# A change to a kernel

A Trainium2 kernel in raw Bass. Each change is traced through the code before it is run; then its result is given, and at the end why.

## The inputs

From the reference program:

~~~python
kernel_name = 'mk_early_fusion_embed_d1_tok_img512_r4_51fb14'
~~~

The reference program's inputs, by name, type and shape:

~~~text
x: float32 [64, 3, 196, 196]
x_txt: int32 [64, 32]
L0_tok_W: float32 [128, 588]
L0_tok_b: float32 [128]
L0_tok_token: float32 [1, 128]
L0_tok_pos: float32 [197, 128]
L0_txt_emb2: float32 [25000, 128]
L0_txt_emb3: float32 [25000, 128]
L0_txt_emb4: float32 [25000, 128]
L0_attn_w: float32 [511]
L0_attn_uv_w: float32 [128, 640]
L0_attn_o_w: float32 [256, 128]
L0_attn_gamma: float32 [2, 128]
L0_attn_beta: float32 [2, 128]
L0_attn_g: float32 []
L0_attn_res_scale: float32 [128]
L0_ffn_gate_w: float32 [8, 128]
L0_ffn_gate_b: float32 [8]
L0_ffn_sw1: float32 [2, 512, 128]
L0_ffn_sb1: float32 [2, 512]
L0_ffn_sw2: float32 [2, 128, 512]
L0_ffn_sb2: float32 [2, 128]
L0_ffn_rw1: float32 [8, 512, 128]
L0_ffn_rb1: float32 [8, 512]
L0_ffn_rw2: float32 [8, 128, 512]
L0_ffn_rb2: float32 [8, 128]
~~~

## The kernel

This version passes the check below. Parts that the changes do not touch are left out, as marked.

~~~python
from collections import namedtuple
from contextlib import ExitStack
import numpy as np
import concourse.bass as bass
from concourse import mybir
FP32 = mybir.dt.float32
FP16 = mybir.dt.float16
I32 = mybir.dt.int32
U32 = mybir.dt.uint32
ALU = mybir.AluOpType
ACT = mybir.ActivationFunctionType
AXX = mybir.AxisListType.X
P = 128
IMGS, CHANNELS, SIDE, GRID = 64, 3, 196, 14
PATCHES = GRID * GRID
PATCH_DIM = CHANNELS * (SIDE // GRID) ** 2
TEXT = 32
SEQ = 1 + PATCHES + TEXT
CHUNKS = ((0, 117), (117, 112))
assert CHUNKS[1][0] + CHUNKS[1][1] == SEQ
PAIRS = IMGS // 2
PAIR_SEQ = 2 * SEQ
PAIR_PATCHES = 2 * PATCHES
NCH = 2 * IMGS
KP, KN = 126, 4
KREST = PATCH_DIM - KP * KN
HID = 128
E_GAU = 256
VOCAB, BASE = 25000, 257
EXPERTS, SHARED, F = 8, 2, 512
NF = F // P
ALL_EXPERTS = EXPERTS + SHARED
W2_AT = ALL_EXPERTS * F
SHARED_W2 = SHARED * F
BLOCK_SLICES = 4
WBLOCK = BLOCK_SLICES * P
SHARED_BLOCKS = 2 * SHARED * NF // BLOCK_SLICES
AGAIN, AGAIN_AT = 6, 18
WBLOCKS = 2 * ALL_EXPERTS * NF // BLOCK_SLICES
TOKENS = IMGS * SEQ
TILE = 256
TILE_CH = TILE // P
TILES = (2 * TOKENS + EXPERTS * (TILE - 1)) // TILE
WORDS = -(-TILES // 4)
# ... lines 45 to 51 stand in the diff
REGION = TOKENS + TILE
ROW_BUFS = 4
GROUP = 2 * len(CHUNKS) * 2
GROUPS = PAIRS // 2
SPARE = EXPERTS * REGION
SLOT_ROWS = SPARE + TILE
UNUSED = float(1 << 20)
EPS = 1e-5
TINY = 1e-30
Done = namedtuple("Done", "t_out r_out centred exps tagged again_out scattered ws_done top_kept slots_up mid_ready sil t_ready routed lg_read w_late b2_up")
class Own:
    def __init__(self, eng, sem, start=0):
        self.eng, self.sem, self.n = eng, sem, start
    def did(self, instruction):
        instruction.then_inc(self.sem, 1)
        self.n = self.n + 1
    def wait(self):
        self.eng.wait_ge(self.sem, self.n)
def settle(eng):
    eng.nop(nofuse=True)
def pair_loop(eng, step, lo, hi):
    for i in range(lo, hi):
        step(i, i % 2)
def build(nc, xmain, xrest, tokw_main, tokw_rest, txt, tokb, token, pos, emb2, emb3, emb4,
          w_rel, uv_w, o_w, gamma, beta, g, res, gate_w, gate_b, ffn_w, ffn_b1, shared_b2, routed_b2, out):
    x2t_dram = nc.dram_tensor("x2t_dram", [PAIRS, P, PAIR_SEQ], FP32).ap()
    x2r_dram = nc.dram_tensor("x2r_dram", [PAIRS, P, 4, ROW], FP32).ap()
    slots_dram = nc.dram_tensor("slots_dram", [SLOT_ROWS, ROW], FP32).ap()
    y_dram = nc.dram_tensor("y_dram", [2 * TOKENS, HID], FP32).ap()
    with ExitStack() as keep:
        def sbuf(name, shape, dt=FP32):
            return keep.enter_context(nc.sbuf_tensor(name, shape, dt))
        bank = [keep.enter_context(nc.psum_tensor(f"bank{b}", [P, 512], FP32)) for b in range(8)]
        acc = sbuf("acc", [P, NCH, HID])
        w_shared = [sbuf(f"w_shared_{h}", [P, 2 * SHARED * F], FP16) for h in ("hi", "lo")]
        w_routed = [[sbuf(f"w_part{part}_{h}", [P, EXPERTS * P], FP16) for part in range(2 * NF)] for h in ("hi", "lo")]
        b1 = sbuf("b1", [P, ALL_EXPERTS * NF])
        ident = sbuf("ident", [P, P])
        top8 = sbuf("top8", [P, NCH, 8])
        slot_2nd = sbuf("slot_2nd", [P, NCH], U32)
        tag_2nd = sbuf("tag_2nd", [P, NCH, 2])
        region_at = sbuf("region_at", [P, EXPERTS])
        next_at = sbuf("next_at", [P, EXPERTS])
        ones = sbuf("ones", [P, P], FP16)
        b2 = sbuf("b2", [P, B2_COLS], FP16)
        shared_col = sbuf("shared_col", [P, SHARED])
        x_cols = sbuf("x_cols", [P, 2, 2, PAIR_SEQ], FP16)
        row_bufs = sbuf("row_bufs", [P, ROW_BUFS, 4, ROW])
        slot_1st = sbuf("slot_1st", [P, 2, GROUP], U32)
        attend, done = embed_and_attend(
            nc, keep, bank, acc, w_shared, w_routed, b1, ident, top8, slot_2nd, tag_2nd, region_at, next_at, ones, b2, shared_col, x_cols, row_bufs, slot_1st,
            xmain, xrest, tokw_main, tokw_rest, txt, tokb, token, pos, emb2, emb3, emb4, w_rel, uv_w, o_w, gamma, beta, g, res,
            gate_w, gate_b, ffn_w, ffn_b1, shared_b2, routed_b2, x2t_dram, x2r_dram, slots_dram)
        experts = experts_and_combine(
            nc, keep, done, bank, acc, w_shared, w_routed, b1, ident, top8, slot_2nd, tag_2nd, region_at, next_at, ones, b2, shared_col, x_cols,
            row_bufs, x2t_dram, x2r_dram, slots_dram, y_dram, out)
        block = keep.enter_context(nc.Block())
        @block.sync
        def _(sp):
            attend["sync"](sp, experts["sync_between"])
            experts["sync"](sp)
        @block.gpsimd
        def _(pool):
            attend["gpsimd"](pool)
            experts["gpsimd"](pool)
        @block.vector
        def _(dve):
            attend["vector"](dve, experts["vector_between"])
            experts["vector"](dve)
        @block.scalar
        def _(act):
            attend["scalar"](act, experts["scalar_between"])
            experts["scalar"](act)
        @block.tensor
        def _(pe):
            attend["tensor"](pe, experts["tensor_between"])
            experts["tensor"](pe)
def embed_and_attend(nc, keep, bank, acc, w_shared, w_routed, b1, ident, top8, slot_2nd, tag_2nd, region_at, next_at, ones, b2, shared_col,
                     x_cols, row_bufs, slot_1st, xmain, xrest, tokw_main, tokw_rest, txt, tokb, token, pos, emb2, emb3, emb4,
                     w_rel, uv_w, o_w, gamma, beta, g, res, gate_w, gate_b, ffn_w, ffn_b1, shared_b2, routed_b2,
                     x2t_dram, x2r_dram, slots_dram):
    with ExitStack() as ctx:
# ... lines 134 to 247 left out
        def block_in_dram(i):
# ... lines 249 to 252 left out
            first = SHARED + half * BLOCK_SLICES
            at = part // NF * W2_AT + first * F
# ... lines 255 to 272 left out
        def sync(sp, between):
# ... lines 274 to 292 left out
            for c, (at, n) in enumerate(CHUNKS):
# ... lines 294 to 296 left out
            for n, row in enumerate((0, B2_LO)):
# ... lines 298 to 331 left out
        def gpsimd(pool):
# ... lines 333 to 337 left out
            for c, (at, _) in enumerate(CHUNKS):
# ... lines 339 to 357 left out
            def gather_text(grp):
# ... lines 359 to 365 left out
                for n, table in enumerate((emb2, emb3)):
# ... lines 367 to 373 left out
            def sum_text(grp):
# ... lines 375 to 377 left out
                pool.tensor_tensor(esum[:, :], emb[:, 0, :], emb[:, 1, :], ALU.add).then_inc(esum1, 1)
                pool.wait_ge(esum1, grp + 1)
                pool.tensor_tensor(esum[:, :], esum[:, :], emb[:, 2, :], ALU.add).then_inc(esum_ready, 1)
# ... lines 381 to 384 left out
            def scatter_rows(b, g, buf):
# ... lines 386 to 388 left out
                for c in range(4):
                    m = CHUNKS[c % 2][1]
# ... lines 391 to 395 left out
            def scatter_again(k, half):
                pool.wait_ge(tagged, k + 1)
                for c in (2 * half, 2 * half + 1):
                    m = CHUNKS[c % 2][1]
# ... lines 400 to 403 left out
            def sum_biases(n):
                if n > 0:
                    pool.wait_ge(b2_up, n)
                if n == 0:
                    pool.wait_ge(b2_loaded, 64)
                    pool.tensor_tensor(shared_col[:, 0:1], shared_col[:, 0:1], shared_col[:, 1:2], ALU.add).then_inc(b2_up, 1)
# ... lines 410 to 415 left out
                elif n == 4:
                    pool.tensor_tensor(b2[:, :], b2[:, :], b2_low[:, :], ALU.add).then_inc(b2_up, 1)
# ... lines 418 to 462 left out
        def vector(dve, between):
# ... lines 464 to 469 left out
            own.did(dve.scalar_tensor_tensor(out=hsh[:, 0, :], in0=tsh[:, 1, :], scalar=float(BASE),
                                             in1=tsh[:, 0, :], op0=ALU.mult, op1=ALU.add))
            for n in (1, 2):
                own.wait()
                own.did(dve.scalar_tensor_tensor(out=hsh[:, n, :], in0=tsh[:, n + 1, :],
                                                 scalar=float(pow(BASE, n + 1, VOCAB)),
                                                 in1=hsh[:, n - 1, :], op0=ALU.mult, op1=ALU.add))
# ... lines 477 to 483 left out
            own.did(dve.scalar_tensor_tensor(out=hsh[:, :, :], in0=hq[:, :, :], scalar=-float(VOCAB),
                                             in1=hsh[:, :, :], op0=ALU.mult, op1=ALU.add))
# ... lines 486 to 488 left out
            own.did(dve.tensor_tensor(hsh[:, :, :], hsh[:, :, :], hq[:, :, :], ALU.add))
# ... lines 490 to 497 left out
            own.did(dve.tensor_tensor(tokbt[:, 1:2], tokbt[:, 1:2], posb[:, 0:1], ALU.add))
            own.did(dve.tensor_scalar(posb[:, 1:1 + PATCHES], posb[:, 1:1 + PATCHES], tokbt[:, 0:1], None, ALU.add))
# ... lines 500 to 514 left out
            def assemble(n, parity):
# ... lines 516 to 518 left out
                dve.tensor_tensor(hT[:, parity, :, 1:1 + PATCHES],
                                  tokb_bank[:, 0:PAIR_PATCHES].rearrange("p (i n) -> p i n", i=2),
                                  posb[:, 1:1 + PATCHES].rearrange("p (o n) -> p o n", o=1)
                                  .to_broadcast([P, 2, PATCHES]), ALU.add).then_inc(hT_ready, 1)
# ... lines 523 to 544 left out
            def front_variance(n):
                dve.wait_ge(mv_ready, n + 1)
                dve.tensor_scalar(var[:, 0, :], mv[:, :, 1], EPS, None, ALU.add).then_inc(var_ready, 1)
                dve.tensor_scalar(var[:, 1, :], mv[:, :, 1], float(HID), TINY, ALU.mult, ALU.add).then_inc(var_ready, 1)
# ... lines 549 to 556 left out
            def residual(n, parity):
# ... lines 558 to 562 left out
                dve.tensor_tensor(part, part, hn[:, parity], ALU.add).then_inc(residual_ready, 1)
            def scores(i, img):
                dve.wait_ge(qk_done, 2 * i + img + 1)
                dve.tensor_tensor(sc[:, img], av_bank[img][:, 0:PAIR_SEQ].rearrange("p (c n) -> p c n", c=2),
                                  rel[:, :, :], ALU.add).then_inc(t_done, 1)
# ... lines 568 to 580 left out
            def middle(i):
# ... lines 582 to 584 left out
                dve.tensor_tensor(part, o_bank[:, :].rearrange("p (c d) -> p c d", c=4), part,
                                  ALU.add).then_inc(mid_ready, 1)
                dve.wait_ge(mid_ready, i + 1)
                norm_stats(i, lambda c: acc[:, bass.ds(4 * i + c, 1), :], stats2, mv2, bn_mid, mv2_ready)
            def mid_variance(i):
# ... lines 590 to 592 left out
                dve.tensor_scalar(var2[:, :], mv2[:, :, 1], EPS, None, ALU.add).then_inc(var2_ready, 1)
# ... lines 594 to 599 left out
            def top(b, parity):
# ... lines 601 to 603 left out
                dve.tensor_tensor(lgs[:, :, :], tokb_bank[:, LOGITS_AT:LOGITS_AT + 4 * EXPERTS].rearrange("p (c e) -> p c e", c=4),
                                  gateb[:, :].rearrange("p (o e) -> p o e", o=1).to_broadcast([P, 4, EXPERTS]),
                                  ALU.add).then_inc(lg_read, 1)
# ... lines 607 to 614 left out
            def choose(g):
# ... lines 616 to 625 left out
                dve.tensor_tensor(both[:, :, :], hot[:, :, 0, :], hot[:, :, 1, :], ALU.add).then_inc(both_up, 1)
            def slots(g, half, used):
# ... lines 628 to 632 left out
                dve.tensor_tensor(place[:, :, :], cols[:, 0:GROUP, :],
                                  next_at[:, :].rearrange("p (o e) -> p o e", o=1).to_broadcast([P, GROUP, EXPERTS]),
                                  ALU.add).then_inc(routed, 1)
                dve.wait_ge(routed, 3 * g + 1)
                dve.tensor_tensor(next_at[:, :], cols[:, GROUP, :], next_at[:, :], ALU.add).then_inc(routed, 1)
# ... lines 638 to 843 left out
        def tensor(pe, between):
# ... lines 845 to 862 left out
            def to_rows(n, parity, grp):
# ... lines 864 to 867 left out
                for img in range(2):
                    for c, (at, rows) in enumerate(CHUNKS):
# ... lines 870 to 873 left out
            def to_columns(src, done):
                for img in range(2):
                    for c, (at, rows) in enumerate(CHUNKS):
# ... lines 877 to 888 left out
            def logits(b, parity):
# ... lines 890 to 895 left out
                for img in range(2):
                    for c, (at, rows) in enumerate(CHUNKS):
# ... lines 898 to 904 left out
            def rank(g):
# ... lines 906 to 910 left out
                for c in range(GROUP):
                    rows = CHUNKS[c % 2][1]
# ... lines 913 to 915 left out
                for c in range(GROUP):
                    rows = CHUNKS[c % 2][1]
                    last = pe.matmul(cols[:, c, :], until[0:rows, :], both[0:rows, c, :], start=False, stop=c == GROUP - 1)
                last.then_inc(placed, 1)
            def uv(i, parity, r):
# ... lines 921 to 928 left out
                if r < 3:
                    at = 2 * E_GAU if r == 0 else (r - 1) * P
                    for n, (w, x) in enumerate(parts):
                        last = pe.matmul(dst[:, 0:PAIR_SEQ], uvw16[:, w, at:at + P], xnT[:, parity, x, :],
                                         start=n == 0, stop=n == 2)
                else:
                    for c, (at, rows) in enumerate(CHUNKS):
                        at += (r - 3) * SEQ
                        for n, (w, x) in enumerate(parts):
# ... lines 938 to 940 left out
            def qk(i, img):
# ... lines 942 to 944 left out
                for c, (at, rows) in enumerate(CHUNKS):
# ... lines 946 to 949 left out
            def av(i, img):
                pe.wait_ge(kern_ready, 2 * i + img + 1)
                pe.wait_ge(sil, 5 * i + 5)
                for e in range(2):
                    for c, (at, rows) in enumerate(CHUNKS):
# ... lines 955 to 958 left out
            def project(i, img):
# ... lines 960 to 962 left out
                for c, (at, rows) in enumerate(CHUNKS):
# ... lines 964 to 1032 left out
class SharedExperts:
    NG = SHARED * NF
    NJ = NG // 2
    def __init__(self, nc, keep, tag, first, count, flip, up_bank, down_bank, acc, w_shared, b1, out_bias, ident, x_cols, gel, hid, y_cols,
                 x2t_dram, before=None, after=None):
        def sem(name):
            return keep.enter_context(nc.semaphore(f"{name}_{tag}"))
        self.first, self.count, self.flip, self.acc, self.x2t_dram = first, count, flip, acc, x2t_dram
        (self.w_hi, self.w_lo), self.b1, self.out_bias, self.ident = w_shared, b1, out_bias, ident
        self.x_cols, self.gel, self.hid, self.y_cols = x_cols, gel, hid, y_cols
        self.up_bank, self.down_bank, self.before = up_bank, down_bank, before
        self.after = after
# ... lines 1045 to 1051 left out
    def up_dst(self, k, f):
        lead = self.before is not None and isinstance(k, int) and k == 0
        return self.up_bank[f % 3 if lead else f % 4][:, 0:PAIR_SEQ]
    def up_free(self, pe, k, f):
        if self.before is not None and isinstance(k, int) and k < 2 and f < (3 if k == 0 else 4):
            if k == 0:
                pe.wait_ge(self.before.sil, 5 * PAIRS)
            else:
                pe.wait_ge(self.gel_ready, self.NG)
                pe.wait_ge(self.before.mid_ready, PAIRS)
        elif self.before is not None and isinstance(k, int) and k == 0:
# ... lines 1063 to 1065 left out
    def load(self, eng, k, parity):
        if not (isinstance(k, int) and k < 2):
            eng.wait_ge(self.up_done, self.NG * (k - 1))
        eng.dma_start(self.x_cols[:, parity].bitcast(FP32).rearrange("p h n -> p (h n)"), self.x2t_dram[self.first + k]
# ... lines 1070 to 1106 left out
        at = self.span(img)
# ... lines 1108 to 1120 left out
        at = self.span(img)
        act.activation(self.y_cols[:, at], self.result(k, img)[:, at], ACT.Identity, bias=self.out_bias).then_inc(self.y_copied, 1)
    def turn(self, pe, k, img=None):
        pe.wait_ge(self.y_copied, self.past + k + 1 + (img or 0))
        dst = self.result(k, img)
        for i in range(2) if img is None else (img,):
            for c, (at, n) in enumerate(CHUNKS):
# ... lines 1128 to 1130 left out
    def accumulate(self, dve, k, img=None):
        dve.wait_ge(self.turned, self.past + k + 1 + (img or 0))
        at, n = (0, 4) if img is None else (2 * img, 2)
        first = 4 * (self.first + k) + at
        part = self.acc[:, first:first + n, :]
        dve.tensor_tensor(part, part, self.result(k, img)[:, at * HID:(at + n) * HID].rearrange("p (c d) -> p c d", c=n),
                          ALU.add).then_inc(self.acc_done, 1)
def experts_and_combine(nc, keep, done, bank, acc, w_shared, w_routed, b1, ident, top8, slot_2nd, tag_2nd, region_at, next_at, ones, b2, shared_col,
                        x_cols, row_bufs, x2t_dram, x2r_dram, slots_dram, y_dram, out):
    LAG = 2
    ROWS_BUFS, TILE_BUFS, Y_BUFS, Y_TILES = 4, 8, 5, 8
    assert TILES <= NCH
    with ExitStack() as ctx:
        def sb(name, shape, dt=FP32):
            return ctx.enter_context(nc.sbuf_tensor(name, shape, dt))
        def sem(name):
            return keep.enter_context(nc.semaphore(name))
        gel_all = sb("gel_all", [P, 2 * NF * TILE])
        hid_all = sb("hid_all", [P, 2 * 2 * SharedExperts.NG * PAIR_SEQ], FP16)
        scratch = sb("scratch", [P, Y_BUFS * 1024])
        tile_no = sb("tile_no", [P, TILES])
        fill = sb("fill", [P, TILE_CH, ROW])
        totals = sb("totals", [P, EXPERTS])
        zeros = sb("zeros", [P, EXPERTS])
        weight_1st = sb("weight_1st", [P, NCH])
        tiles_i = sb("tiles_i", [P, EXPERTS], I32)
        tiles_f = sb("tiles_f", [P, EXPERTS])
        ends = sb("ends", [P, EXPERTS])
        jump = sb("jump", [P, EXPERTS])
        fill_at = sb("fill_at", [P, EXPERTS], I32)
        tile_e = sb("tile_e", [P, 2 + 4 * WORDS])
        word_f = sb("word_f", [P, WORDS])
        experts_word = sb("experts_word", [P, WORDS], I32)
        base_f = sb("base_f", [P, TILES])
        tile_base = sb("tile_base", [P, TILES], I32)
        expd = scratch[:, 0:1024].rearrange("p (c e) -> p c e", e=8)
        place = scratch[:, 1024:2048].rearrange("p (c e) -> p c e", e=EXPERTS)
        picked = scratch[:, 2048:3072].rearrange("p (c e) -> p c e", e=EXPERTS)
        y = scratch[:, :].rearrange("p (b i c w) -> p b i c w", b=Y_BUFS, i=2, c=2)
        rows_s = row_bufs
        gel_s = gel_all[:, 0:4 * PAIR_SEQ].rearrange("p (j f n) -> p j f n", j=2, f=2)
        hid_s = hid_all[:, :].rearrange("p (s h f n) -> p s h f n", s=2, h=2, n=PAIR_SEQ)
        gel = gel_all[:, :].rearrange("p (s f n) -> p s f n", s=2, f=NF)
        hid = hid_all[:, 0:4 * 2 * NF * TILE].rearrange("p (s h f n) -> p s h f n", s=4, h=2, f=NF)
        tags = sb("tags_r", [P, TILE_BUFS, TILE_CH, 2])
        y_cols = sb("y_cols", [P, PAIR_SEQ])
        xT = sb("xT_r", [P, TILE_BUFS, 2, TILE], FP16)
        slots_16 = slots_dram.bitcast(FP16)
        y_sb = sb("y_sb", [P, Y_TILES, TILE_CH, HID])
        y_row = sb("y_row", [P, Y_TILES, TILE_CH], U32)
        down_bank = bank[5:7]
        up_bank = ((bank[1], bank[3]), (bank[4], bank[7]))
        set_up, own_s = sem("set_up"), sem("own_s")
        centred, exps, tagged = done.centred, done.exps, done.tagged
        tags_up, tables_up = sem("tags_up"), sem("tables_up")
        scratch_up, scaled, filled = sem("scratch_up"), sem("scaled"), sem("filled")
        rows_in = [sem(f"rows_in{n}") for n in range(ROWS_BUFS)]
        scattered = [sem(f"scattered{n}") for n in range(ROWS_BUFS)]
        fill_out = sem("fill_out")
        tile_in = [sem(f"tile_in{n}") for n in range(TILE_BUFS)]
        up_done, down_done = sem("rup_done"), sem("rdown_done")
        gel_ready, hid_hi, hid_ready = sem("rgel_ready"), sem("rhid_hi"), sem("rhid_ready")
        y_ready, row_set = sem("y_ready"), sem("row_set")
        y_out = [sem(f"y_out{n}") for n in range(Y_TILES)]
        y_in = [sem(f"y_in{n}") for n in range(Y_BUFS)]
        summed = [sem(f"summed{n}") for n in range(Y_BUFS)]
        added, stored = sem("added"), sem("stored")
        early = SharedExperts(nc, keep, "a", 0, EARLY_PAIRS, EARLY_PAIRS % 2, up_bank[0] + up_bank[1], down_bank, acc, w_shared, b1, shared_col[:, 0:1], ident, x_cols,
                              gel_s, hid_s, y_cols, x2t_dram, before=done)
        late = SharedExperts(nc, keep, "b", EARLY_PAIRS, LATE_PAIRS, 1, up_bank[0] + up_bank[1], down_bank, acc, w_shared, b1, shared_col[:, 0:1], ident, x_cols,
                             gel_s, hid_s, y_cols, x2t_dram, after=early)
        NG, NJ = SharedExperts.NG, SharedExperts.NJ
        N_SET = 2
        y_v = y_dram.rearrange("(b i s k) d -> b s i (k d)", i=2, s=SEQ, k=2)
        out_v = out.rearrange("(b i) s d -> b s i d", i=2)
        def spread(ap, n):
            return ap.rearrange("p (o e) -> p o e", o=1).to_broadcast([P, n, EXPERTS])
        def repeat(ap, n):
            return ap.rearrange("p (c o) -> p c o", o=1).to_broadcast([P, n, EXPERTS])
        def reaches(t, n):
            return not (isinstance(t, int) and t < n)
        def combined(k, half):
            slot, first = 2 * k + half, 4
            per = (PAIRS - 2) / (2 * LATE_PAIRS - first)
            return range(int(per * max(slot - first, 0)), int(per * max(slot - first + 1, 0)))
        def uses(n, bufs, total):
            return len(range(n, total, bufs))
        class Experts:
            def __init__(self, eng):
                self.eng = eng
            def load(self, j):
                self.word = self.eng.value_load(experts_word[0:1, bass.ds(j, 1)], min_val=0, max_val=EXPERTS ** 6 - 1)
                self.known = {}
            def of(self, n, unit):
                if (n, unit) not in self.known:
                    at, to = 3 * (n + 2), unit.bit_length() - 1
                    moved = self.word >> (at - to) if at >= to else self.word * 2 ** (to - at)
                    self.known[n, unit] = self.eng.snap(moved & ((EXPERTS - 1) * unit), min_val=0, max_val=(EXPERTS - 1) * unit)
                return self.known[n, unit]
        def of_expert(table, at, unit, n, chosen):
            return table[:, at:at + (EXPERTS - 1) * unit + n][:, bass.ds(chosen, n)]
        def tiles(eng, step):
            for t in range(TILES):
                step(t, t % 8, t // 4)
        def sync_between(sp):
            sp.wait_ge(done.again_out[0], 64 * uses(0, 2, AGAIN))
            for k in range(2):
                sp.wait_ge(done.t_out[k], 16)
                early.load(sp, k, k)
        def sync(sp):
            def load_rows(n):
                b = n % ROWS_BUFS
                if n >= ROWS_BUFS:
                    sp.wait_ge(scattered[b], 64 * (n // ROWS_BUFS))
                else:
                    sp.wait_ge(done.scattered[b], 64 * PAIRS // ROW_BUFS)
                    sp.wait_ge(done.r_out[b], 16 * PAIRS // ROW_BUFS)
                sp.dma_start(rows_s[:, b], x2r_dram[AGAIN + n]).then_inc(rows_in[b], 16)
            def fill_tail(e):
                at = sp.value_load(fill_at[0:1, e:e + 1], min_val=0, max_val=SPARE)
                sp.dma_start(slots_dram[bass.ds(at, TILE), :].rearrange("(c p) w -> p c w", p=P),
                             fill[:, :, :]).then_inc(fill_out, 16)
            def load_tile(t):
                b = t % TILE_BUFS
                at = sp.value_load(tile_base[0:1, t:t + 1], min_val=0, max_val=SPARE)
                if t >= TILE_BUFS:
                    sp.wait_ge(up_done, 2 * (t - TILE_BUFS + 1))
                    sp.wait_ge(row_set, t - TILE_BUFS + 1)
                    sp.wait_ge(y_ready, t - TILE_BUFS + 1)
                sp.dma_start(xT[:, b], slots_16[bass.ds(at, TILE), 0:2 * HID], transpose=True).then_inc(tile_in[b], 16)
                sp.dma_start(tags[:, b], slots_dram[bass.ds(at, TILE), HID:].rearrange("(c p) w -> p c w", p=P)
                             ).then_inc(tile_in[b], 16)
            def load_y(i):
                b = i % Y_BUFS
# ... lines 1265 to 1271 stand in the diff
                    sp.dma_start(out_v[i, at:at + n], acc[0:n, 4 * i:4 * i + 4, :].rearrange("p (i c) d -> p i c d", c=2)[:, :, c, :]
                                 ).then_inc(stored, 16)
            for n in range(PAIRS - AGAIN):
                load_rows(n)
                if n == ROWS_BUFS - 1:
                    sp.wait_ge(filled, 2)
                    sp.dma_start(slots_dram[SPARE:SPARE + TILE, :].rearrange("(c p) w -> p c w", p=P),
                                 fill[:, :, :]).then_inc(fill_out, 16)
                if 12 <= n < 12 + EXPERTS:
                    sp.wait_ge(tables_up, 3)
                    fill_tail(n - 12)
            sp.wait_ge(fill_out, 16 * (EXPERTS + 1))
            for b in range(ROWS_BUFS):
                sp.wait_ge(scattered[b], 64 * uses(b, ROWS_BUFS, PAIRS - AGAIN))
            sp.wait_ge(done.again_out[1], 64 * uses(1, 2, AGAIN))
            for t in range(TILES):
                load_tile(t)
                if t == TILE_BUFS - 1:
                    sp.wait_ge(early.up_done, NG * EARLY_PAIRS)
                    late.load(sp, 0, 0)
                    late.load(sp, 1, 1)
            for s in range(Y_TILES):
                sp.wait_ge(y_out[s], 16 * TILE_CH * uses(s, Y_TILES, TILES))
            for i in range(Y_BUFS):
                load_y(i)
            for i in range(PAIRS):
                store(i)
                if i + Y_BUFS < PAIRS:
                    load_y(i + Y_BUFS)
            sp.wait_ge(stored, 32 * PAIRS)
        def gpsimd(pool):
            pool.memset(fill[:, :, :], 0.0).then_inc(filled, 1)
            pool.wait_ge(filled, 1)
            pool.memset(fill[:, :, HID:HID + 1], UNUSED).then_inc(filled, 1)
            pool.iota(tile_no[:, :], pattern=[[1, TILES]], base=0, channel_multiplier=0,
                      allow_small_or_imprecise_dtypes=True).then_inc(set_up, 1)
            pool.memset(zeros[:, :], 0.0).then_inc(set_up, 1)
            def scatter_rows(n):
                b = n % ROWS_BUFS
                pool.wait_ge(tagged, AGAIN + n + 1)
                for c in range(4):
                    m = CHUNKS[c % 2][1]
                    at = 4 * (AGAIN + n) + c
                    pool.indirect_dma_start(
                        out=slots_dram, in_=rows_s[0:m, b, c, :], in_offset=None,
                        out_offset=bass.IndirectOffsetOnAxis(ap=slot_2nd[0:m, at:at + 1], axis=0)
                    ).then_inc(scattered[b], 16)
            def scatter_y(t):
                s = t % Y_TILES
                pool.wait_ge(row_set, t + 1)
                pool.wait_ge(y_ready, t + 1)
                for c in range(TILE_CH):
                    pool.indirect_dma_start(
                        out=y_dram, in_=y_sb[:, s, c, :], in_offset=None,
                        out_offset=bass.IndirectOffsetOnAxis(ap=y_row[:, s, c:c + 1], axis=0),
                        bounds_check=2 * TOKENS - 1, oob_is_err=False).then_inc(y_out[s], 16)
# ... lines 1328 to 1335 stand in the diff
            pool.memset(scratch[:, :], 0.0).then_inc(scratch_up, 1)
            for t in range(TILES):
                scatter_y(t)
            for i in range(PAIRS):
                sum_y(i)
        def scalar_between(act, part):
            if part == 0:
                act.wait_ge(done.w_late, 16)
                for f in range(4):
                    early.gelu(act, 0, f)
            else:
                for f in range(4, NG):
                    early.gelu(act, 0, f)
                act.wait_ge(done.t_out[0], 32)
                early.load(act, 2, 0)
                for f in range(NG):
                    early.gelu(act, 1, f)
                act.wait_ge(done.b2_up, B2_STEPS)
                early.copy_out(act, 0)
                act.wait_ge(done.t_out[1], 32)
                early.load(act, 3, 1)
        def scalar(act):
            act.wait_ge(centred, 2)
            act.activation(expd, expd, ACT.Exp).then_inc(exps, 1)
            for parity in range(2):
                act.wait_ge(done.t_out[parity], 16 * PAIRS // 2)
            def tag_rows(n, b):
                act.wait_ge(rows_in[b], 4 * (n - b) + 16)
                at = 4 * (AGAIN + n)
                act.activation(rows_s[:, b, :, HID:], tag_2nd[:, at:at + 4, :], ACT.Copy).then_inc(tagged, 1)
            def pair(i):
                def due(slot):
                    return range(1 + 7 * slot // 8, 1 + 7 * (slot + 1) // 8)
                for f in range(NG):
                    early.gelu(act, i, f)
                    if f % 4 == 2:
                        for n in due(2 * i - 4 + f // 4):
                            if n < PAIRS - AGAIN:
                                tag_rows(n, n % ROWS_BUFS)
                early.copy_out(act, i - 1)
                if i + 2 < EARLY_PAIRS:
                    early.load(act, i + 2, i % 2)
            act.wait_ge(tags_up, 1)
            tag_rows(0, 0)
            for i in range(2, EARLY_PAIRS):
                pair(i)
            def out_y(t, s8):
                act.wait_ge(down_done, t + 1)
                if reaches(t, Y_TILES):
                    act.wait_ge(y_out[s8], 2 * TILE_CH * (t - s8))
                for c in range(TILE_CH):
                    last = act.activation(y_sb[:, s8, c, :], down_bank[s8 % 2][:, c * HID:(c + 1) * HID], ACT.Copy,
                                          scale=tags[:, s8, c, 1:2])
                last.then_inc(y_ready, 1)
            def gelu(t, s8, e, half):
                act.wait_ge(up_done, 2 * t + half + 1)
                if reaches(t, 2):
                    act.wait_ge(hid_ready, t - 1)
                for f in (2 * half, 2 * half + 1):
                    act.activation(gel[:, s8 % 2, f, :], up_bank[s8 % 2][half][:, (f % 2) * TILE:(f % 2 + 1) * TILE],
                                   ACT.Gelu, bias=of_expert(b1, SHARED * NF + f, NF, 1, e)).then_inc(gel_ready, 1)
            def step(t, s8, four):
                if s8 % 4 == 0:
                    experts.load(four)
                e = experts.of(s8 % 4, NF)
                gelu(t, s8, e, 0)
                gelu(t, s8, e, 1)
                if reaches(t, LAG):
                    out_y(t - LAG, (s8 - LAG) % 8)
            experts = Experts(act)
            act.wait_ge(tables_up, 3)
            early.copy_out(act, EARLY_PAIRS - 1)
            act.wait_ge(early.hid_ready, NJ * EARLY_PAIRS)
            tiles(act, step)
# ... lines 1410 to 1416 stand in the diff
                last.then_inc(scaled, 1)
            for k in range(LATE_PAIRS):
                for f in range(NG):
                    late.gelu(act, k, f)
                    if k == 0 and f == 3:
                        out_y(TILES - 1, (TILES - 1) % 8)
                    if f % 4 == 3:
                        for i in combined(k, f // 4):
                            scale_y(i)
                if k > 0:
                    late.copy_out(act, k - 1)
                if k + 2 < LATE_PAIRS:
                    late.load(act, k + 2, k % 2)
            for i in range(PAIRS - 2, PAIRS):
                scale_y(i)
            for img in range(2):
                late.copy_out(act, LATE_PAIRS - 1, img)
        def vector_pair(dve, i, parity):
            for j in range(NJ):
                early.split(dve, i, parity, j)
                if j == 1:
                    early.accumulate(dve, i - 2)
        def vector_between(dve, part):
            early.split(dve, 0, 0, part)
        def vector(dve):
            own = Own(dve, own_s)
            def after(instruction):
                own.did(instruction)
                own.wait()
            def pair(i, parity):
                vector_pair(dve, i, parity)
            for j in range(2):
                early.split(dve, 1, 1, j)
            dve.wait_ge(done.top_kept, PAIRS)
            dve.tensor_tensor(expd, top8[:, :, :], top8[:, :, 0:1].to_broadcast([P, NCH, 8]),
                              ALU.subtract).then_inc(centred, 1)
            for j in range(2, NJ):
                early.split(dve, 1, 1, j)
            dve.wait_ge(exps, 2)
            dve.tensor_copy(tag_2nd[:, 4 * AGAIN:, 1], expd[:, 4 * AGAIN:, 1]).then_inc(tags_up, 1)
            pair(2, 0)
            after(dve.reduce_sum(weight_1st[:, :], expd, axis=AXX))
            dve.reciprocal(weight_1st[:, :], weight_1st[:, :])
            pair(3, 1)
            dve.wait_ge(done.slots_up, GROUPS)
            after(dve.tensor_tensor(totals[:, :], next_at[:, :], region_at[:, :], ALU.subtract))
            after(dve.tensor_scalar(tiles_i[:, :], totals[:, :], float(TILE - 1), None, ALU.add))
            after(dve.tensor_scalar(tiles_i[:, :], tiles_i[:, :], TILE.bit_length() - 1, None, ALU.arith_shift_right))
            after(dve.tensor_copy(tiles_f[:, :], tiles_i[:, :]))
            dve.wait_ge(set_up, N_SET)
            own.did(dve.tensor_scalar(jump[:, :], tiles_f[:, :], -float(TILE), float(REGION), ALU.mult, ALU.add))
            after(dve.tensor_tensor_scan(ends[:, :], tiles_f[:, :], zeros[:, :], 0.0, ALU.add, ALU.add))
            dve.tensor_tensor(fill_at[:, :], totals[:, :], region_at[:, :], ALU.add).then_inc(tables_up, 1)
            pair(4, 0)
            past = picked[:, 0:TILES, :]
            own.did(dve.memset(tile_e[:, :], 0.0))
            after(dve.tensor_tensor(past, repeat(tile_no[:, :], TILES), spread(ends[:, :], TILES), ALU.is_ge))
            own.did(dve.tensor_tensor(place[:, 0:TILES, :], past, spread(jump[:, :], TILES), ALU.mult))
            after(dve.reduce_sum(tile_e[:, 2:2 + TILES], past, axis=AXX))
            pair(5, 1)
            after(dve.reduce_sum(base_f[:, :], place[:, 0:TILES, :], axis=AXX))
            own.did(dve.tensor_scalar(tile_e[:, 2:2 + TILES], tile_e[:, 2:2 + TILES], float(EXPERTS - 1), None, ALU.min))
            after(dve.scalar_tensor_tensor(out=base_f[:, :], in0=tile_no[:, :], scalar=float(TILE), in1=base_f[:, :],
                                           op0=ALU.mult, op1=ALU.add))
            dve.tensor_scalar(tile_base[:, :], base_f[:, :], float(SPARE), None, ALU.min).then_inc(tables_up, 1)
            after(dve.tensor_copy(word_f[:, :], tile_e[:, 0:4 * WORDS:4]))
            for n in range(1, 6):
                after(dve.scalar_tensor_tensor(out=word_f[:, :], in0=tile_e[:, n:n + 4 * WORDS - 3:4], scalar=float(EXPERTS ** n),
                                               in1=word_f[:, :], op0=ALU.mult, op1=ALU.add))
            dve.tensor_copy(experts_word[:, :], word_f[:, :]).then_inc(tables_up, 1)
            pair_loop(dve, pair, 6, EARLY_PAIRS)
            early.accumulate(dve, EARLY_PAIRS - 2)
            def y_rows(t, s8):
                dve.wait_ge(tile_in[s8], 4 * (t - s8) + 32)
                if reaches(t, Y_TILES):
                    dve.wait_ge(y_out[s8], 2 * TILE_CH * (t - s8))
                dve.tensor_copy(y_row[:, s8, :], tags[:, s8, :, 0]).then_inc(row_set, 1)
            def split(t, s8):
                s = s8 % 4
                dve.wait_ge(gel_ready, NF * t + NF)
                if reaches(t, 4):
                    dve.wait_ge(down_done, t - 3)
                else:
                    dve.wait_ge(early.down_done, EARLY_PAIRS - (1 if t < 3 else 0))
# ... lines 1501 to 1503 left out
            def step(t, s8, four):
                split(t, s8)
                y_rows(t, s8)
                if t == 0:
                    early.accumulate(dve, EARLY_PAIRS - 1)
            tiles(dve, step)
            def add_y(i):
                dve.wait_ge(scaled, i + 1)
                if i >= EARLY_PAIRS:
                    dve.wait_ge(late.acc_done, i - EARLY_PAIRS + 1 + (i == PAIRS - 1))
                part = acc[:, 4 * i:4 * i + 4, :]
                dve.tensor_tensor(part, part, y[:, i % Y_BUFS].rearrange("p i c w -> p (i c) w")[:, :, 0:HID],
                                  ALU.add).then_inc(added, 1)
            dve.wait_ge(down_done, TILES - 2)
            for k in range(LATE_PAIRS):
# ... lines 1519 to 1527 left out
            late.accumulate(dve, LATE_PAIRS - 2)
            add_y(PAIRS - 2)
            for img in range(2):
                late.accumulate(dve, LATE_PAIRS - 1, img)
# ... lines 1532 to 1550 left out
        def tensor(pe):
            def pair(i, parity):
                tensor_pair(pe, i, parity)
            pair_loop(pe, pair, 2, EARLY_PAIRS)
# ... lines 1555 to 1566 left out
            def down(t, s8, n):
# ... lines 1568 to 1572 left out
                else:
                    pe.wait_ge(early.acc_done, EARLY_PAIRS)
# ... lines 1575 to 1588 left out
            def step(t, s8, four):
# ... lines 1590 to 1595 left out
                if t == 0:
                    early.turn(pe, EARLY_PAIRS - 1)
# ... lines 1598 to 1607 left out
            early.down(pe, EARLY_PAIRS - 1, 0)
            early.turn(pe, EARLY_PAIRS - 2)
            early.down(pe, EARLY_PAIRS - 1, 1)
            for j in range(2, NJ):
                early.down(pe, EARLY_PAIRS - 1, j)
            pe.wait_ge(early.gel_ready, NG * EARLY_PAIRS)
# ... lines 1614 to 1622 left out
            for k in range(1, LATE_PAIRS):
# ... lines 1624 to 1629 left out
            for j in range(NJ):
                late.down(pe, LATE_PAIRS - 1, j, 0)
            late.turn(pe, LATE_PAIRS - 2)
            for j in range(NJ):
                late.down(pe, LATE_PAIRS - 1, j, 1)
            for img in range(2):
                late.turn(pe, LATE_PAIRS - 1, img)
# ... lines 1637 to 1690 left out
~~~

## The check

Each version is built for the chip and then run in the instruction-level simulator with its race detector on. The run must end, and the outputs must be finite and agree with the reference within bounds. A version can fail by a data race, a semaphore race, a deadlock, NaN or inf, wrong values, a read of memory that it has not written, or a refusal by the build. The simulator fills memory that was never written with NaN and refuses most reads of bytes that still belong to an earlier tile.

## Change 1, to the kernel above

~~~diff
--- before.py
+++ after.py
@@ -45,7 +45,7 @@
 B2_LO = 32
 B2_COLS = EXPERTS * HID
 B2_STEPS = 5
-EARLY_PAIRS = 18
+EARLY_PAIRS = 19
 LATE_PAIRS = PAIRS - EARLY_PAIRS
 LOGITS_AT = PAIR_PATCHES
 ROW = HID + 2
@@ -1265,7 +1265,7 @@
                 if i == 0:
                     sp.wait_ge(scratch_up, 1)
                 for c, (at, n) in enumerate(CHUNKS):
-                    sp.dma_start(y[0:n, b, :, c, 0:HID], y_v[i, at:at + n, :, 0:HID]).then_inc(y_in[b], 16)
+                    sp.dma_start(y[0:n, b, :, c, :], y_v[i, at:at + n]).then_inc(y_in[b], 16)
             def store(i):
                 sp.wait_ge(added, i + 1)
                 for c, (at, n) in enumerate(CHUNKS):
@@ -1328,8 +1328,8 @@
             def sum_y(i):
                 b = i % Y_BUFS
                 pool.wait_ge(y_in[b], 32 * (i // Y_BUFS + 1))
-                for c, (at, n) in enumerate(CHUNKS):
-                    pool.dma_start(y[0:n, b, :, c, 0:HID], y_v[i, at:at + n, :, HID:], accum_op=ALU.add).then_inc(summed[b], 16)
+                both_y = y[:, b].rearrange("p i c w -> p (i c) w")
+                pool.tensor_tensor(both_y[:, :, 0:HID], both_y[:, :, 0:HID], both_y[:, :, HID:], ALU.add).then_inc(summed[b], 1)
             for n in range(PAIRS - AGAIN):
                 scatter_rows(n)
             pool.wait_ge(tables_up, 3)
@@ -1410,7 +1410,7 @@
             out_y(TILES - 2, (TILES - 2) % 8)
             act.wait_ge(hid_ready, TILES)
             def scale_y(i):
-                act.wait_ge(summed[i % Y_BUFS], 32 * (i // Y_BUFS + 1))
+                act.wait_ge(summed[i % Y_BUFS], i // Y_BUFS + 1)
                 for c in range(4):
                     part = y[:, i % Y_BUFS, c // 2, c % 2, 0:HID]
                     last = act.activation(part, part, ACT.Copy, scale=weight_1st[:, 4 * i + c:4 * i + c + 1])
~~~

### Trace

1. The diff, in order.
 - `EARLY_PAIRS` goes 18 to 19, so `LATE_PAIRS` goes 14 to 13. This touches the early `flip`, `x_cols`, `hid_all` slots, early/late wait counts and `combined`.
 - `load_y`: each row now brings both halves (256 words) into `y`; `y_in` still gets 16 per DMA.
 - `sum_y`: two accumulating DMAs become one GpSimd `tensor_tensor`; `summed` rises by 1 instead of 32.
 - `scale_y`: the `summed` wait becomes `i // Y_BUFS + 1`.

2. Shapes of the load. `scratch` has 5*1024 words, and `y` is `(b i c w)` with b=5, i=2, c=2, so w=256. `y_v` is `b s i (k d)` with k*d = 256. `y[0:n, b, :, c, :]` and `y_v[i, at:at + n]` are both [n, 2, 256]. The shapes agree.

3. Is the new GpSimd add legal and initialised? All operands are fp32 in SBUF; the PSUM ban is not touched. `both_y` spans 128 partitions, while the DMAs fill 117 and 112. The rest comes from `pool.memset(scratch[:, :], 0.0).then_inc(scratch_up, 1)`, and SP waits `scratch_up` before load 0. `pool.wait_ge(y_in[b], 32 * (i // Y_BUFS + 1))` counts two DMAs of 16: 32 for i=0, 64 for i=5, 224 for i=31. The add has written or zeroed inputs.

4. Can `load_y` overwrite a buffer in use? `load_y(i + 5)` follows `store(i)`, which waits `added >= i + 1`. `add_y(i)` waits `scaled`, `scale_y(i)` waits `summed`, and the add waits `y_in`. For i=0 the chain holds before load 5. The new count matches too: i=0 wants 1, i=5 wants 2, i=31 wants 7 on `summed[1]`, whose users are 1, 6, ..., 31, seven in all.

5. Does odd `EARLY_PAIRS` disturb `hid_all`? One early slot is 2*8*458 = 7328 elements; one routed slot is 2*4*256 = 2048. Tiles 0 to 2 lie below 6144, inside early slot 0, and their wait on `early.down_done` asks only for `EARLY_PAIRS - 1 = 18`. Pair 18 has parity 0. If its slot were plain parity, tile 0 would write into pair 18's slot, and this wait alone would not cover the reads of it. The constructor now receives `flip = 19 % 2 = 1`, which could move pair 18 to slot 1; `split` and `result` are left out. Early pair 0 would then move as well, and the earlier buffers under that space are also left out. No finding can rest on this.

6. Does `x_cols` survive? `early.load(act, i + 2, i % 2)` ends with i=16, loading pair 18 into parity 0. `late.load` waits `early.up_done >= NG * EARLY_PAIRS` = 152 before either parity is reloaded. This closes.

7. Does ScalarE still scale every pair? `combined` divides `PAIRS - 2` = 30 pairs over slots: `per = (PAIRS - 2) / (2 * LATE_PAIRS - first)`. Before: 30/24 = 1.25, exact in binary, and int(1.25*24) = 30. Now: 30/22 = 15/11, not exact.
 - First trips: slots 0 to 3 are empty. Slot 4 gives range(0, 1), slot 5 range(1, 2), slot 6 range(2, 4).
 - A middle trip: slot 14 gives int(13.63) to int(15.0 or just under). Neighbouring ranges share their bound, so a rounding there only shifts a pair to the next slot.
 - The last: slot 25 (k=12, half 1) gives int(per*21)=28 up to int(per*22).

8. Is `int(per*22)` equal to 30? In [1, 2) a double's unit is u = 2^-52. 2^10 is 1 mod 11, so 2^52 is 4 and 15*2^52 is 60, or 5, mod 11. Since 5 < 5.5 the quotient rounds down, by 5/11 u. Times 22, the exact product is 30 - 10u. Doubles in [16, 32) are 16u apart, so the choices are 30 (distance 10u) and 30 - 16u (distance 6u). The product rounds to 30 - 16u, and `int` gives 29. The last range is {28}; pair 29 belongs to no slot.

9. Is pair 29 picked up elsewhere? After the loop stands `for i in range(PAIRS - 2, PAIRS): scale_y(i)`, which covers 30 and 31 only. All `scale_y` calls are printed: 29 in the loop (0 to 28) and two after it. `scaled` therefore stops at 31.

10. Who needs 32? `add_y(31)` does `dve.wait_ge(scaled, i + 1)`, that is 32. `store(31)` does `sp.wait_ge(added, i + 1)`, also 32. The DVE lines inside its late loop are left out, but whichever way they divide the pairs, any `add_y(31)` waits for a value never reached, and without it (or without `add_y(29)`) `added` cannot reach 32. SP then never passes its stores. The hang holds on every schedule.

11. Ranking: the missing `scale_y(29)` is certain and leaves DVE and SP waiting near the end. The `hid_all` parity question is only possible, since `flip` appears made for it. The new GpSimd add is sound. The forecast is a run that does not end.

Verdict before the run: it deadlocks (chance of passing: 4 in 100).

### Result

The version deadlocked.

~~~text
DeadlockException: Deadlock detected!
simulate(): machine quiescent with 5 timeline(s) still parked — deadlock:
  Core 0: DVE is stuck at I-11190 (EventSemaphore, just before kernel.py:1515): scaled (Sem194) is 31 and must be >= 32. Everything found on this core that adds to it has run; ACT I-18924 (Activation, kernel.py:1416) is the last in program order.
  Core 0: SP is stuck at I-3618 (DMACopy, kernel.py:1272): added (Sem238) is 30 and must be >= 31. DVE I-11191 (TensorTensor, kernel.py:1515) would add 1, but comes 1 instruction after I-11190, where DVE is stuck.
  Core 0: PL is stuck at I-35318 (EventSemaphore, just after kernel.py:1332): barrier_Pool_Activation_PE_DVE_SP_gather (Sem96) is 2 and must be >= 4. SP I-35315 (Drain, just after kernel.py:1272) would add 1, but comes 5 instructions after I-3618, where SP is stuck; 1 more instruction would add to it.
  Core 0: PE is stuck at I-35312 (EventSemaphore, just after kernel.py:1129): barrier_Pool_Activation_PE_DVE_SP_release (Sem97) is 0 and must be >= 1. PL I-35319 (EventSemaphore) would add 4, but comes 1 instruction after I-35318, where PL is stuck.
  Core 0: ACT is stuck at I-35310 (EventSemaphore, just after kernel.py:1122): barrier_Pool_Activation_PE_DVE_SP_release (Sem97) is 0 and must be >= 1. PL I-35319 (EventSemaphore) would add 4, but comes 1 instruction after I-35318, where PL is stuck.
~~~

## Trying a fix

Steps 8 and 9 found this fault: ACT's `scaled` total of 31 leaves DVE's `add_y(31)` short of 32, and `added` at 30 leaves SP's `store(30)` short of 31. `combined` must partition all 30 pairs exactly; integer floor division supplies that.

~~~diff
--- before.py
+++ after.py
@@ -1212,6 +1212,6 @@
         def combined(k, half):
             slot, first = 2 * k + half, 4
-            per = (PAIRS - 2) / (2 * LATE_PAIRS - first)
-            return range(int(per * max(slot - first, 0)), int(per * max(slot - first + 1, 0)))
+            pairs, spans = PAIRS - 2, 2 * LATE_PAIRS - first
+            return range(pairs * max(slot - first, 0) // spans, pairs * max(slot - first + 1, 0) // spans)
         def uses(n, bufs, total):
             return len(range(n, total, bufs))
~~~

The last range becomes {28, 29}, so `scaled` can reach 32; slot 14 also regains pair 14. `add_y(29)` needs eleven late accumulations at k=12, likely available as `k - 2` is 10. Its buffer depends on `add_y(24)`, three slots earlier. The left-out DVE loop likely shares `combined`. The remaining risk is a race or wrong values from the changed early `flip`, which the deadlock could have hidden; a pass is likelier. Chance of passing: 82 in 100.

The patched version passed the check.

The run confirms that whole-number boundaries let every wait finish with matching outputs; the patched version was not run on a chip. The patch cures the fault, adds no wait and gives up no part of the change. That the DVE loop shares `combined`, and that the accumulations come early enough there, were guesses at left-out lines; the pass agrees with them without printing those lines. No other line had to change for the check to pass.

## Why change 1 failed

A wait for a count ends only when the increments add up to at least that count; the rule comes from the code. Before the change, the exact step 30/24 = 1.25 kept the truncated ranges covering every pair.

A chip would hang too: the program holds too few increments of `scaled` for the wait in `add_y(31)`, and the Trainium skill's page on debugging hangs lists unsatisfiable semaphore waits as a cause.

The trace in hindsight. The forecast of a deadlock was right. Steps 7 and 8 decided it, with the rounding of the last boundary; steps 9 and 10 carried it to the wait that is never met.

Step 10 left the DVE loop open. The message shows `add_y(31)` waiting, and `added` at 30 points to `add_y(29)` missing as well. Step 5 left its question open because of left-out lines (`split`, `result`); the pass of the patched version, with `flip` still 1, shows that the simulator finds no race there. The same pass agrees with steps 3 and 4 on the GpSimd add and the `summed` counts.

To carry over. When a constant that feeds a float-scaled, truncated partition of work changes, compute the last boundary in floating point and check that the pieces still cover every item that a later semaphore count expects.
